# # Rescheduling the last three trips of a fused attention and gated-scan pipeline: batch 30's output projection in another PSUM bank, and tail work reordered on three engines

A Trainium2 kernel in raw Bass, reviewed for correctness before it was run.

## The reference

~~~python
import numpy as np
import jax
import jax.numpy as jnp
def _softmax(x, axis=-1):
    return jax.nn.softmax(x, axis=axis)
def _gelu(x):
    return jax.nn.gelu(x, approximate=True)
def _silu(x):
    return jax.nn.silu(x)
def _sigmoid(x):
    return jax.nn.sigmoid(x)
def _layernorm(x, axis=-1, eps=1e-05):
    m = jnp.mean(x, axis=axis, keepdims=True)
    v = jnp.var(x, axis=axis, keepdims=True)
    return (x - m) / jnp.sqrt(v + eps)
def _scatter_add(tgt, idx, src, axis=0):
    return tgt.at[idx].add(src)
def _segment_sum(src, seg, n):
    return jax.ops.segment_sum(src, seg, n)
kernel_name = 'mk_seq_preln_d1_jaxref_r8_d2fe36'
def setup_inputs(seed: int=0):
    np.random.seed(seed)
    _w = jnp.asarray
    def _L0_attn_setup():
        import jax, jax.numpy as jnp
        import numpy as np
        EPS = float(np.finfo(np.float32).eps)
        THETA = 10000.0
        def rms_norm(x, weight):
            var = jnp.mean(jnp.square(x), axis=-1, keepdims=True)
            return x * jax.lax.rsqrt(var + EPS) * weight
        def rotate_half(x):
            x1 = x[..., ::2]
            x2 = x[..., 1::2]
            return jnp.stack((-x2, x1), axis=-1).reshape(x.shape)
        def apply_rope(t):
            d = t.shape[-1]
            n = t.shape[-2]
            inv_freq = 1.0 / THETA ** (jnp.arange(0, d, 2, dtype=jnp.float32) / d)
            freqs = jnp.arange(n, dtype=jnp.float32)[:, None] * inv_freq[None, :]
            freqs = jnp.repeat(freqs, 2, axis=-1)
            cos = jnp.cos(freqs).astype(t.dtype)
            sin = jnp.sin(freqs).astype(t.dtype)
            return t * cos + rotate_half(t) * sin
        key = jax.random.key(seed)
        k1, k2, k3, k4 = jax.random.split(key, 4)
        b, n, dim = (4, 256, 128)
        heads, dim_head, n_pm = (16, 64, 4)
        dim_inner = heads * dim_head
        return {'x': jax.random.normal(k1, (b, n, dim), dtype=jnp.float32), 'norm_weight': jnp.ones((dim,), dtype=jnp.float32), 'w_qkv': jax.random.normal(k2, (3 * dim_inner, dim), dtype=jnp.float32) * dim ** (-0.5), 'w_out': jax.random.normal(k3, (dim, dim_inner), dtype=jnp.float32) * dim_inner ** (-0.5), 'persist_mem': jax.random.normal(k4, (heads, n_pm, dim_head), dtype=jnp.float32)}
    _L0_attn_in = _L0_attn_setup()
    def _L0_ffn_setup():
        import jax, jax.numpy as jnp
        import numpy as np
        from jax import lax
        T, B, I, M, O = (32, 64, 128, 128, 128)
        def _xavier(key, shape):
            fan_out, fan_in = shape
            limit = float(np.sqrt(6.0 / (fan_in + fan_out)))
            return jax.random.uniform(key, shape, jnp.float32, -limit, limit)
        key = jax.random.key(seed)
        ks = jax.random.split(key, 9)
        x = jax.random.normal(ks[0], (T, B, I), jnp.float32)
        return {'x': x, 'wf': _xavier(ks[1], (M, I)), 'uf': _xavier(ks[2], (M, M)), 'bf': jnp.zeros((M,), jnp.float32), 'wi': _xavier(ks[3], (M, I)), 'ui': _xavier(ks[4], (M, M)), 'bi': jnp.zeros((M,), jnp.float32), 'wc': _xavier(ks[5], (M, I)), 'uc': _xavier(ks[6], (M, M)), 'bc': jnp.zeros((M,), jnp.float32), 'wo': _xavier(ks[7], (O, I)), 'uo': _xavier(ks[8], (O, M)), 'bo': jnp.zeros((O,), jnp.float32), 'in_c': jnp.zeros((M,), jnp.float32)}
    _L0_ffn_in = _L0_ffn_setup()
    _d = {'L0_attn_x': _L0_attn_in['x'], 'L0_attn_norm_weight': _L0_attn_in['norm_weight'], 'L0_attn_w_qkv': _L0_attn_in['w_qkv'], 'L0_attn_w_out': _L0_attn_in['w_out'], 'L0_attn_persist_mem': _L0_attn_in['persist_mem'], 'L0_ffn_wf': _L0_ffn_in['wf'], 'L0_ffn_uf': _L0_ffn_in['uf'], 'L0_ffn_bf': _L0_ffn_in['bf'], 'L0_ffn_wi': _L0_ffn_in['wi'], 'L0_ffn_ui': _L0_ffn_in['ui'], 'L0_ffn_bi': _L0_ffn_in['bi'], 'L0_ffn_wc': _L0_ffn_in['wc'], 'L0_ffn_uc': _L0_ffn_in['uc'], 'L0_ffn_bc': _L0_ffn_in['bc'], 'L0_ffn_wo': _L0_ffn_in['wo'], 'L0_ffn_uo': _L0_ffn_in['uo'], 'L0_ffn_bo': _L0_ffn_in['bo'], 'L0_ffn_in_c': _L0_ffn_in['in_c']}
    _x0 = _d['L0_attn_x']
    _d['L0_attn_x'] = jax.random.normal(jax.random.fold_in(jax.random.key(seed), 1), (32, 256, 128), dtype=_x0.dtype)
    del _x0
    return _d
def reference(L0_attn_x, L0_attn_norm_weight, L0_attn_w_qkv, L0_attn_w_out, L0_attn_persist_mem, L0_ffn_wf, L0_ffn_uf, L0_ffn_bf, L0_ffn_wi, L0_ffn_ui, L0_ffn_bi, L0_ffn_wc, L0_ffn_uc, L0_ffn_bc, L0_ffn_wo, L0_ffn_uo, L0_ffn_bo, L0_ffn_in_c):
    def _L0_attn_ref(x, norm_weight, w_qkv, w_out, persist_mem):
        import jax, jax.numpy as jnp
        import numpy as np
        EPS = float(np.finfo(np.float32).eps)
        THETA = 10000.0
        def rms_norm(x, weight):
            var = jnp.mean(jnp.square(x), axis=-1, keepdims=True)
            return x * jax.lax.rsqrt(var + EPS) * weight
        def rotate_half(x):
            x1 = x[..., ::2]
            x2 = x[..., 1::2]
            return jnp.stack((-x2, x1), axis=-1).reshape(x.shape)
        def apply_rope(t):
            d = t.shape[-1]
            n = t.shape[-2]
            inv_freq = 1.0 / THETA ** (jnp.arange(0, d, 2, dtype=jnp.float32) / d)
            freqs = jnp.arange(n, dtype=jnp.float32)[:, None] * inv_freq[None, :]
            freqs = jnp.repeat(freqs, 2, axis=-1)
            cos = jnp.cos(freqs).astype(t.dtype)
            sin = jnp.sin(freqs).astype(t.dtype)
            return t * cos + rotate_half(t) * sin
        b, n, _ = x.shape
        heads, n_pm, dim_head = persist_mem.shape
        h = rms_norm(x, norm_weight)
        qkv = h @ w_qkv.T
        q, k, v = jnp.split(qkv, 3, axis=-1)
        def split_heads(t):
            return t.reshape(b, n, heads, dim_head).transpose(0, 2, 1, 3)
        q, k, v = (split_heads(q), split_heads(k), split_heads(v))
        q = apply_rope(q)
        k = apply_rope(k)
        pm = jnp.broadcast_to(persist_mem[None], (b, heads, n_pm, dim_head))
        k = jnp.concatenate([pm, k], axis=2)
        v = jnp.concatenate([pm, v], axis=2)
        kv_len = k.shape[2]
        scale = dim_head ** (-0.5)
        scores = jnp.einsum('bhid,bhjd->bhij', q, k) * scale
        i = jnp.arange(n)[:, None]
        j = jnp.arange(kv_len)[None, :]
        causal = j <= i + (kv_len - n)
        scores = jnp.where(causal, scores, jnp.finfo(scores.dtype).min)
        attn = jax.nn.softmax(scores, axis=-1)
        out = jnp.einsum('bhij,bhjd->bhid', attn, v)
        out = out.transpose(0, 2, 1, 3).reshape(b, n, heads * dim_head)
        return out @ w_out.T
    def _L0_ffn_ref(x, wf, uf, bf, wi, ui, bi, wc, uc, bc, wo, uo, bo, in_c):
        import jax, jax.numpy as jnp
        import numpy as np
        from jax import lax
        T, B, I, M, O = (32, 64, 128, 128, 128)
        def _xavier(key, shape):
            fan_out, fan_in = shape
            limit = float(np.sqrt(6.0 / (fan_in + fan_out)))
            return jax.random.uniform(key, shape, jnp.float32, -limit, limit)
        batch = x.shape[1]
        c0 = jnp.broadcast_to(in_c, (batch, in_c.shape[0]))
        def step(c, xt):
            ft = jax.nn.sigmoid(xt @ wf.T + c @ uf.T + bf)
            it = jax.nn.sigmoid(xt @ wi.T + c @ ui.T + bi)
            gt = jnp.tanh(xt @ wc.T + c @ uc.T + bc)
            c = ft * c + it * gt
            return (c, None)
        c_final, _ = lax.scan(step, c0, x)
        h = jnp.tanh(jnp.einsum('tbi,oi->tbo', x, wo) + c_final @ uo.T + bo)
        return h
    x = L0_attn_x
    x = x + _L0_attn_ref(_layernorm(x, axis=-1), L0_attn_norm_weight, L0_attn_w_qkv, L0_attn_w_out, L0_attn_persist_mem)
    x = x + _L0_ffn_ref(_layernorm(x, axis=-1), L0_ffn_wf, L0_ffn_uf, L0_ffn_bf, L0_ffn_wi, L0_ffn_ui, L0_ffn_bi, L0_ffn_wc, L0_ffn_uc, L0_ffn_bc, L0_ffn_wo, L0_ffn_uo, L0_ffn_bo, L0_ffn_in_c)
    return x
_drawn_inputs = setup_inputs
def setup_inputs(seed=0):
    import zlib
    import numpy as np
    out = dict(_drawn_inputs(seed))
    spreads = {'L0_attn_norm_weight': (1.0, 0.2),
     'L0_ffn_bf': (0.0, 0.661),
     'L0_ffn_bi': (0.0, 0.677),
     'L0_ffn_bc': (0.0, 0.1),
     'L0_ffn_bo': (0.0, 0.1),
     'L0_ffn_in_c': (0.0, 0.8)}
    factors = {}
    for name, (base, spread) in spreads.items():
        noise = np.random.default_rng([zlib.crc32(name.encode()), seed]).standard_normal(out[name].shape)
        drawn = base * np.exp(spread * noise) if base else spread * noise
        out[name] = jnp.asarray(drawn.astype(out[name].dtype))
    for name, factor in factors.items():
        out[name] = (out[name] * factor).astype(out[name].dtype)
    return out
~~~

## The kernel before

This version passed the check below.

Parts that the change does not touch are left out, as marked.

~~~python
import concourse.bass as bass
from concourse import mybir
from contextlib import ExitStack
NB, NT, D = 32, 256, 128
NH, DH, NPM = 16, 64, 4
DI = NH * DH
P = 128
NPAIR = NH // 2
QT = NT // P
NKEY = NT + NPM
NEND = NKEY - 2 * P
Q1 = P - NPM
QE = NT - NEND
C0 = NT - Q1 + NPM
SCOL = C0 + NT
CHUNKS = [(0, 0, C0), (1, Q1, 0)]
HB = P // 2
BLOCKS = [(0, 0, 0), (1, HB - NPM, 0), (2, P - NPM, 1), (3, P + HB - NPM, 1)]
SW0 = P + NPM
KE = NPAIR // 2 * NEND
WS = 64.0
RS = 256.0
LOWEST = -3e38
LOW_FILL = -1e30
EPS_LN = 1e-5
EPS_RMS = 1.1920928955078125e-07
GATES = 3
CONSTS_F32 = [("ident", P), ("cos", 2 * NT), ("sin", 2 * NT), ("ones_sum", 4 * 32), ("ones_end", 2 * P)]
CONSTS_CAST = [("sel_shift", NPAIR), ("ident", P), ("mask_q", SW0 + NKEY), ("mask_end", NPAIR // 2 * NEND),
# ... lines 30 to 40 left out
def build(nc, x, x_last, w_qkv_t, w_out_t, norm_w, pm_k, pm_v, ffn_w, ffn_b, bo_row, consts_f32, consts_cast,
          out):
    f32, f16, bf16 = mybir.dt.float32, mybir.dt.float16, mybir.dt.bfloat16
    ALU = mybir.AluOpType
    ACT = mybir.ActivationFunctionType
    AX = mybir.AxisListType
    C32, _ = const_slices(CONSTS_F32)
    CS, NCONST = const_slices(CONSTS_CAST)
    ctx = ExitStack()
    with ctx:
        def sb(name, shape, dt):
            return ctx.enter_context(nc.sbuf_tensor(name, shape, dt))
        def sem(name):
            return ctx.enter_context(nc.semaphore(name))
# ... lines 55 to 132 left out
        linv_dram = nc.dram_tensor("linv_scratch", [2, 32, 2, NT], f32, kind="Internal").ap()
        v_end_dram = nc.dram_tensor("v_end_scratch", [P, DI], f32, kind="Internal").ap()
        bank = [ctx.enter_context(nc.psum_tensor(f"bank{i}", [P, 512], f32)) for i in range(2)]
        ps_proj, ps_work = bank
        ps_st = ctx.enter_context(nc.psum_tensor("bank_st", [P, 2, 512], f32))
        ps_sm = ctx.enter_context(nc.psum_tensor("bank_sm", [P, 2, 512], f32))
        ps_pv = ctx.enter_context(nc.psum_tensor("bank_pv", [P, 512], f32))
        ps_sum = ctx.enter_context(nc.psum_tensor("bank_sum", [P, 512], f32))
        S = {n: sem(n) for n in (
# ... lines 142 to 144 left out
            "qk_proj qk_read swapped0 swapped1 rope_sum hi_done sm_ready max_done top_tr top_copied "
            "st_ready exp_done prob_added pv_ready raw_done sum_ready linv_done linv_stored spread0 spread1 norm_done y_ready x1_done "
            "v_ready v_done v_end sx_done sx_rstd xn_ready xt_ready xt_hi_done xt_lo_done gate_ready gate_read c_hi_done state_done "
            "end_exp end_summed end_added k_end_done lin_ready pre_done cf_ready cf_done fin_sum fin_sum_pool fin_tanh fin_out fin_out_pool stored "
            "dve_tick pool_tick dve_pro dve_s dve_h dve_b dve_c pool_h pool_b").split()}
        POOL_H = 4
# ... lines 151 to 153 left out
        FB = 2
        FIN_DVE, FIN_POOL = (0, 1, 3, 5, 6, 8, 9, 11, 12, 14, 15), (2, 4, 7, 10, 13)
        FIN_STORE = (0, 1, 3, 2, 5, 6, 4, 8, 9, 7, 11, 12, 10, 14, 13, 15)
        XCH = (0, 1, 4)
# ... lines 158 to 160 left out
        out_d = out.rearrange("b (q p) d -> p b q d", p=P)
        def at3(t, b):
            return t[:, b, :] if isinstance(b, int) else t[:, bass.ds(b, 1), :].rearrange("p o n -> p (o n)")
        def at3s(t, b, lo, hi):
            return t[:, b, lo:hi] if isinstance(b, int) else t[:, bass.ds(b, 1), lo:hi].rearrange("p o n -> p (o n)")
        def real(b):
            return not isinstance(b, int) or 0 <= b < NB
        def iterations(eng, body):
            for j in range(NB + 3):
                body(j, j % 2)
        OWN = (slice(0, 64), slice(64, 128))
        SIDE = (0, 1, 1, 0)
        def st_cols(blk):
            kb, q0, kc = BLOCKS[blk]
            first = CHUNKS[kc][2] + q0 - CHUNKS[kc][1]
            return slice(first, first + NT - q0)
        def proj_bank(j, s):
            return ps_work if j == 0 and s in (1, 3) else ps_proj
        WCH = ((0, 2), (2, 5), (5, NPAIR))
        def pairs(w, lo, hi_):
            return w[:, 0:2 * DI].rearrange("p (u n) -> p u n", u=2)[:, :, lo * P:hi_ * P]
        def fin_pre(g):
            return pre[:, FB * g:FB * g + FB, :]
        def fin_x(g):
            return x_sb[:, FB * g:FB * g + FB, :]
        def over_batches(c):
            return c.unsqueeze(1).to_broadcast([P, FB, QT * D])
        def cf_bank(i):
            return (ps_st, ps_sm)[i][:, 0, 0:NT]
        def xt_bank(cj):
            return ps_pv if cj == NB - 1 else ps_work
        def rinv_last(n):
            return (ps_st, ps_sm)[n // 2][:, n % 2, :]
        block = ctx.enter_context(nc.Block())
        @block.sync
        def _(sp):
            def const_f32(t, name):
                return sp.dma_start(t, consts_f32[:, C32[name][0]:C32[name][1]])
            def load_x(i):
                lo, hi = XCH[i], XCH[i + 1]
                sp.dma_start(x_sb[:, lo:hi, :].rearrange("p b (q d) -> p b q d", q=QT),
                             x_d[:, lo:hi, :, :]).then_inc(ld_x[i], 16)
            sp.dma_start(x_end[:, :], x_last).then_inc(S["ld_end"], 16)
            load_x(0)
# ... lines 205 to 252 left out
            def body(j, p):
                a, b, c = real(j), real(j - 1), real(j - 2)
                for s in range(NPAIR):
# ... lines 256 to 261 left out
                    if j == 1 and s == 3:
                        sp.wait_ge(S["ve_copied"], 2)
                        sp.dma_start(v_end_dram, raw[:, 1, 0:4, :].rearrange("p c n -> p (c n)")).then_inc(S["ve_stored"], 16)
                    if b and s == 3:
                        tails(j - 1, 1)
# ... lines 267 to 280 left out
        def _(pool):
            G = nc.gpsimd
# ... lines 283 to 296 left out
            def factors(n, count, base):
# ... lines 298 to 300 left out
                pool.wait_ge(S["pool_h"], base + 1)
                G.tensor_tensor(u, u, e1_e2[:, 0:n], ALU.add).then_inc(S["pool_h"], 1)
                G.tensor_tensor(sh_m[:, 0:n], sh_mv[:, 0:n, 0], minus[:, 0:n], ALU.mult).then_inc(S["pool_h"], 1)
                pool.wait_ge(S["pool_h"], base + 3)
# ... lines 305 to 309 left out
            def prob_add(bj, s):
                wait(pool, S["sum_ready"], 4 * bj + (s - 4) // 2 + 1)
                pool.wait_ge(S["exp_done"], NPAIR * bj + s + 1)
                G.tensor_tensor(prob_2[:, s % 4, :, :], prob[:, s % 4, :, 0:NT - Q1], prob[:, s % 4, :, C0 + Q1:SCOL],
                                ALU.add).then_inc(S["prob_added"], 1)
            def rope_add(j, s):
                wait(pool, S["st_ready"], NPAIR * (j - 1) + s + 1)
                pool.wait_ge(swapped[s % 2], 32 * (NPAIR // 2 * j + s // 2 + 1))
                G.tensor_tensor(qk[:, s, :].rearrange("p (u n) -> p u n", u=2)[:, :, 0:NT],
                                rope_a[:, (NPAIR * j + s) % 3, :].rearrange("p (u n) -> p u n", u=2),
                                rope_c[:, s % 2, :].rearrange("p (u n) -> p u n", u=2),
                                ALU.add).then_inc(S["rope_sum"], 1)
            def rstd(cj):
                pool.wait_ge(S["sx_done"], cj + 1)
                G.tensor_tensor(sx_b[:, :], sx_mv[:, :, 1], eps[:, 0:QT], ALU.add).then_inc(S["pool_b"], 1)
                wait(pool, S["xn_ready"], cj)
                G.tensor_tensor(sx_m[:, :], sx_mv[:, :, 0], minus[:, 0:QT], ALU.mult).then_inc(S["pool_b"], 1)
# ... lines 327 to 344 left out
            def fin_add(g):
                G.tensor_tensor(fin_pre(g), fin_pre(g), over_batches(cf[:, :]), ALU.add).then_inc(S["fin_sum_pool"], 1)
            def fin_res(g):
                pool.wait_ge(S["fin_tanh"], g + 1)
                G.tensor_tensor(fin_x(g), fin_x(g), fin_pre(g), ALU.add).then_inc(S["fin_out_pool"], 1)
            pool.wait_ge(S["cf_done"], 1)
            pool.wait_ge(S["x1_done"], NB)
            fin_add(FIN_POOL[0])
            for i in range(1, len(FIN_POOL)):
# ... lines 354 to 357 left out
        def _(act):
            A = nc.scalar
# ... lines 360 to 368 left out
            act.dma_start(f_raw, ffn_w).then_inc(S["ld_ffn"], 16)
            act.dma_start(wo_sb[:, :, :], w_out_t.rearrange("(c p) d -> p c d", p=P)).then_inc(S["ld_wo"], 16)
            def load_batch(n):
                act.dma_start(x_sb[:, n, :].rearrange("p (q d) -> p q d", q=QT), x_d[:, n, :, :]).then_inc(ld_b[n % 4], 16)
            def h_high(b, par):
                act.wait_ge(S["h_tr"], b + 1)
                wait(act, S["v_ready"], 4 * (b - 2) + 4)
                A.activation(h_hi[:, par, NPM:NKEY], ps_work[:, 0:NT], ACT.Copy, scale=nw[:, :]).then_inc(S["h_hi_done"], 1)
            h_high(0, 0)
            act.wait_ge(S["end_tr"], 1)
            A.activation(h_end[:, 0, :], ps_sum[:, 0:P], ACT.Copy, scale=nw[:, :]).then_inc(S["end_hi"], 1)
            act.wait_ge(S["ld_wv"], 16)
            cast(A.activation(w_hi[:, 2 * DI:3 * DI], w_raw[:, 2 * DI:3 * DI], ACT.Copy, scale=WS))
# ... lines 382 to 428 left out
            def copy_top(j, half):
# ... lines 430 to 433 left out
                last.then_inc(S["top_copied"], 1)
            def raw_copy(bj, par, s):
                act.wait_ge(S["pv_ready"], NPAIR * bj + s + 1)
                if s == 0:
                    wait(act, S["y_ready"], bj - 1)
                if isinstance(bj, int) and bj == 1 and s == 0:
                    act.wait_ge(S["ve_stored"], 16)
                A.activation(raw[:, par, s, :], ps_pv[:, 0:NT], ACT.Copy, scale=1.0 / RS).then_inc(S["raw_done"], 1)
            def value_copy(bj, m):
                kc, col = m % 2, m // 2 * 512
# ... lines 444 to 447 left out
            def gate_tanh_last(dj):
# ... lines 449 to 453 left out
                act.wait_ge(S["gate_ready"], 2 * dj + 2)
                A.activation(th[:, 2, :], ps_proj[:, 0:NT], ACT.Tanh, bias=bias_raw[:, 2:3],
                             scale=1.0 / WS).then_inc(S["gate_read"], 1)
                act.wait_ge(S["gate_ready"], 2 * dj + 3)
                A.activation(at3(pre, dj), ps_sum[:, NT:2 * NT], ACT.Copy).then_inc(S["pre_done"], 1)
            def gate_tanh(dj, part):
                act.wait_ge(S["gate_ready"], 2 * dj + part + 1)
                if part == 0:
                    act.wait_ge(S["state_done"], dj + 1)
                    A.activation(th[:, 0, :], ps_work[:, 0:NT], ACT.Tanh, bias=bias_half[:, 0:1], scale=0.5 / WS)
                    A.activation(th[:, 1, :], ps_work[:, NT:2 * NT], ACT.Tanh, bias=bias_half[:, 1:2],
                                 scale=0.5 / WS).then_inc(S["gate_read"], 1)
                else:
                    A.activation(th[:, 2, :], ps_work[:, 0:NT], ACT.Tanh, bias=bias_raw[:, 2:3], scale=1.0 / WS)
                    A.activation(at3(pre, dj), ps_work[:, NT:2 * NT], ACT.Copy).then_inc(S["gate_read"], 1)
            def state_high(dj):
                act.wait_ge(S["dve_s"], 3 * dj + 3)
                A.activation(c_hi[:, :], c2[:, :], ACT.Copy).then_inc(S["c_hi_done"], 1)
            def first_norm(n):
                act.wait_ge(S["h_rstd"], n + 1)
                act.wait_ge(S["h_tr"], n)
                for q in range(QT):
                    last = A.activation(xn0[:, q * D:(q + 1) * D], at3s(x_sb, n, q * D, (q + 1) * D), ACT.Identity,
                                        bias=sh_m[:, q:q + 1], scale=sh_r[:, q:q + 1])
                last.then_inc(S["h_xn"], 1)
            def second_norm(cj):
                act.wait_ge(S["sx_rstd"], cj + 1)
                wait(act, S["xt_ready"], cj)
                for q in range(QT):
                    last = A.activation(xn[:, q * D:(q + 1) * D], at3s(x_sb, cj, q * D, (q + 1) * D), ACT.Identity,
                                        bias=sx_m[:, q:q + 1], scale=sx_r[:, q:q + 1])
                last.then_inc(S["xn_ready"], 1)
            def xt_high(cj):
                act.wait_ge(S["xt_ready"], cj + 1)
                wait(act, S["gate_ready"], 2 * cj)
                A.activation(xt_hi[:, :], xt_bank(cj)[:, 0:NT], ACT.Copy).then_inc(S["xt_hi_done"], 1)
            def body(j, p):
                a, b, c, d = real(j), real(j - 1), real(j - 2), real(j - 3)
                for s in range(NPAIR):
                    if s == 3 and b:
                        copy_top(j - 1, 1)
                    if s == 7 and a:
                        copy_top(j, 0)
                    if s == 4 and real(j + 4):
                        load_batch(j + 4)
                    if s == 0 and d:
                        xt_high(j - 3)
                    if s == 1 and d and j - 3 == NB - 1:
                        gate_tanh_last(j - 3)
                    elif s in (1, 2) and d and j - 3 < NB - 1:
                        gate_tanh(j - 3, s - 1)
                    if s < 2 and j == 1:
                        end_values(s)
                    if s in (3, 4) and b:
                        value_copy(j - 1, s - 1)
                    if s == 5 and real(j + 1):
                        h_high(j + 1, 1 - p)
                    if s == 6 and a:
                        value_copy(j, 0)
                    if s == 7 and a:
                        value_copy(j, 1)
                    if s == 7 and c:
                        second_norm(j - 2)
                    if b:
                        exp(j - 1, s)
                    if s == 0 and c:
                        raw_copy(j - 2, p, NPAIR - 1)
                    if s >= 1 and b:
                        raw_copy(j - 1, 1 - p, s - 1)
                    if s == 0 and b:
                        hi(j - 1, NPAIR - 1)
                    if s >= 1 and a:
                        hi(j, s - 1)
                    if s == 1 and b:
                        end_keys(j - 1, 1)
                    if s == 6 and a:
                        end_keys(j, 0)
                    if s == 2 and real(j + 1):
                        first_norm(j + 1)
                    if s == 5 and d:
                        state_high(j - 3)
                    if j == 0 and s == 4:
                        mask_cast()
                    if isinstance(j, int) and j == 1 and s == 4:
                        late_casts()
            iterations(nc.scalar, body)
            act.wait_ge(S["cf_ready"], 2)
            A.copy(cf[:, :], cf_bank(1)).then_inc(S["cf_done"], 1)
            for g in range(NB // FB):
                if g in FIN_DVE:
                    act.wait_ge(S["fin_sum"], FIN_DVE.index(g) + 1)
                else:
                    act.wait_ge(S["fin_sum_pool"], FIN_POOL.index(g) + 1)
                A.activation(fin_pre(g), fin_pre(g), ACT.Tanh, scale=1.0 / WS).then_inc(S["fin_tanh"], 1)
        @block.vector
        def _(dve):
            V = nc.vector
# ... lines 551 to 557 left out
            def moments(src, mv, n):
                for q in range(n):
                    last = V.bn_aggr(mv[:, q, :], src[:, q, :])
                return last
            def normalise(q, src):
                return V.tensor_scalar(xn0[:, q * D:(q + 1) * D], src, sh_mv[:, q, 0:1], sh_r[:, q:q + 1],
                                       ALU.subtract, ALU.mult)
            def h_low(b, par):
                dve.wait_ge(S["h_hi_done"], b + 1)
                V.scalar_tensor_tensor(h_lo[:, par, NPM:NKEY], ps_work[:, 0:NT], nw[:, :], h_hi[:, par, NPM:NKEY],
                                       ALU.mult, ALU.subtract).then_inc(S["h_lo_done"], 1)
            V.memset(ps_sm[:, :, :], 0.0)
# ... lines 570 to 572 left out
            dve.wait_ge(ld_x[0], 16)
            V.bn_stats(sh[:, 0, :], x_sb[:, 0, 0:D])
            link(V.bn_stats(sh[:, 1, :], x_sb[:, 0, D:2 * D]))
            moments(sh, sh_mv, QT + 1).then_inc(S["h_stats"], 1)
            def w_low(i):
# ... lines 578 to 614 left out
            def maxima(j, s):
# ... lines 616 to 619 left out
                for q, c0, n in ((0, 0, SW0), (1, SW0, NKEY)):
                    for e in range(2):
                        ins = V.tensor_tensor_reduce(masked[:, e, c0:c0 + n], ps_sm[:, e, c0:c0 + n], mask_q[:, c0:c0 + n],
                                                     1.0, LOWEST, ALU.add, ALU.max,
                                                     top[:, s // 4, q, 64 * e + s:64 * e + s + 1])
                ins.then_inc(S["max_done"], 1)
            def end_sum(bj):
                dve.wait_ge(S["end_exp"], 2 * bj + 2)
                wait(dve, S["sum_ready"], 4 * bj)
                V.tensor_reduce(prob_end_sum[:, :, :], prob_end[:, bj % 2, :, :, :].rearrange("p e s q -> p e q s"), AX.X,
                                ALU.add).then_inc(S["end_summed"], 1)
            def end_add(cj, par):
                dve.wait_ge(S["raw_done"], NPAIR * cj + NPAIR)
                o = raw[:, par, :, QE:NT]
                V.scalar_tensor_tensor(o, ps_pv[:, NT:NT + NPAIR * NEND].rearrange("p (s n) -> p s n", s=NPAIR), 1.0 / RS, o,
                                       ALU.mult, ALU.add).then_inc(S["end_added"], 1)
            def invert(cj):
                dve.wait_ge(S["sum_ready"], 4 * cj + 4)
                wait(dve, S["linv_stored"], 32 * cj)
                V.reciprocal(linv[:, :], ps_sum[:, 0:NT]).then_inc(S["linv_done"], 1)
            def divide(cj, par, n):
                if n == 0:
                    dve.wait_ge(S["end_added"], cj + 1)
                o = raw[:, par, 2 * n:2 * n + 2, :]
                if cj == NB - 1:
                    dve.wait_ge(S["lin_ready"], n + 1)
                    V.tensor_tensor(o, rinv_last(n).rearrange("p (s n) -> p s n", s=2), o, ALU.mult).then_inc(S["norm_done"], 1)
                    return
                if n % 2 == 0:
                    dve.wait_ge(spread[n // 2], 32 * (cj + 1))
                V.scalar_tensor_tensor(o, rinv[:, 2 * n:2 * n + 2, :], 1.0, o, ALU.mult, ALU.mult).then_inc(S["norm_done"], 1)
            def residual(cj):
                dve.wait_ge(S["y_ready"], cj + 1)
                V.tensor_tensor(at3(x_sb, cj), ps_sum[:, NT:2 * NT], at3(x_sb, cj), ALU.add).then_inc(S["x1_done"], 1)
            def second_stats(cj):
                dve.wait_ge(S["x1_done"], cj + 1)
                hold()
                V.bn_stats(sx[:, 0, :], at3s(x_sb, cj, 0, D))
                V.bn_stats(sx[:, 1, :], at3s(x_sb, cj, D, 2 * D)).then_inc(S["dve_c"], 1)
                dve.wait_ge(S["dve_c"], cj + 1)
                wait(dve, S["sx_rstd"], cj)
                hold()
                moments(sx, sx_mv, QT).then_inc(S["sx_done"], 1)
            def first_stats(n):
                if n == 1:
                    dve.wait_ge(ld_x[1], 16)
                if n >= 4:
                    dve.wait_ge(ld_b[n % 4], 16 * (n // 4))
                dve.wait_ge(S["h_xn"], n)
                V.bn_stats(sh[:, 0, :], at3s(x_sb, n, 0, D))
                V.bn_stats(sh[:, 1, :], at3s(x_sb, n, D, 2 * D)).then_inc(S["dve_h"], 1)
                dve.wait_ge(S["dve_h"], n)
                hold()
                moments(sh, sh_mv, QT).then_inc(S["h_stats"], 1)
            def xt_low(cj):
                dve.wait_ge(S["xt_hi_done"], cj + 1)
                V.tensor_tensor(xt_lo[:, :], xt_bank(cj)[:, 0:NT], xt_hi[:, :], ALU.subtract).then_inc(S["xt_lo_done"], 1)
            def state(dj, part):
                if part == 0:
                    dve.wait_ge(S["gate_read"], 2 * dj + 2)
                    V.scalar_tensor_tensor(ga[:, :], th[:, 0, :], 1.0, c2[:, :], ALU.add, ALU.mult).then_inc(S["dve_s"], 1)
                    V.scalar_tensor_tensor(gb[:, :], th[:, 1, :], 1.0, th[:, 2, :], ALU.add, ALU.mult).then_inc(S["dve_s"], 1)
                elif part == 1:
                    dve.wait_ge(S["dve_s"], 3 * dj + 2)
                    V.scalar_tensor_tensor(c2[:, :], ga[:, :], 0.5, gb[:, :], ALU.mult, ALU.add).then_inc(S["dve_s"], 1)
                else:
                    dve.wait_ge(S["c_hi_done"], dj + 1)
                    V.scalar_tensor_tensor(c_lo[:, :], c2[:, :], 1.0, c_hi[:, :], ALU.mult,
                                           ALU.subtract).then_inc(S["state_done"], 1)
            def body(j, p):
                a, b, c, d, n = real(j), real(j - 1), real(j - 2), real(j - 3), real(j + 1)
                for s in range(NPAIR):
                    if j == 1 and s == 6:
                        scan_starts()
                    if a:
                        rotate(j, s)
                    if s == 1 and c:
                        end_add(j - 2, p)
                    if s == 0 and d:
                        xt_low(j - 3)
                    if s == 5 and c and j - 2 < NB - 1:
                        divide(j - 2, p, 2)
                        divide(j - 2, p, 3)
                    if s == 5 and n:
                        h_low(j + 1, 1 - p)
                    if s == 6 and c:
                        residual(j - 2)
                    if s < 3 and b:
                        maxima(j - 1, s + 5)
                    if s >= 3 and a:
                        maxima(j, s - 3)
                    if j == 0 and s == 5:
                        end_low()
                    if s == 0 and n:
                        first_stats(j + 1)
                    if s == 1 and c:
                        invert(j - 2)
                    if s == 3 and c and j - 2 == NB - 1:
                        divide(j - 2, p, 0)
                        divide(j - 2, p, 1)
                    if s == 3 and d:
                        state(j - 3, 0)
                    if s == 4 and c and j - 2 == NB - 1:
                        divide(j - 2, p, 2)
                        divide(j - 2, p, 3)
                    if s == 4 and c and j - 2 < NB - 1:
                        divide(j - 2, p, 0)
                        divide(j - 2, p, 1)
                    if s == 4 and d:
                        state(j - 3, 1)
                    if s == 6 and c:
                        second_stats(j - 2)
                    if s == 6 and b:
                        end_sum(j - 1)
                    if s == 6 and d:
                        state(j - 3, 2)
            iterations(nc.vector, body)
            def fin_add(g):
                V.scalar_tensor_tensor(fin_pre(g), fin_pre(g), 1.0, over_batches(cf_bank(0)), ALU.mult,
                                       ALU.add).then_inc(S["fin_sum"], 1)
            def fin_res(g):
                dve.wait_ge(S["fin_tanh"], g + 1)
                V.scalar_tensor_tensor(fin_x(g), fin_x(g), 1.0, fin_pre(g), ALU.mult, ALU.add).then_inc(S["fin_out"], 1)
            dve.wait_ge(S["cf_ready"], 1)
            fin_add(FIN_DVE[0])
            for i in range(1, len(FIN_DVE)):
                if FIN_DVE[i] == NB // FB - 1:
                    dve.wait_ge(S["pre_done"], 1)
                fin_add(FIN_DVE[i])
# ... lines 749 to 751 left out
        def _(pe):
            T = nc.tensor
# ... lines 754 to 761 left out
            pe.wait_ge(S["end_xn"], 1)
            T.transpose(ps_sum[:, 0:P], xn0[:, QT * D:(QT + 1) * D], ident_f[:, :]).then_inc(S["end_tr"], 1)
            SPLIT = [(0, 0), (0, 1), (1, 0)]
            H, W, FW = (h_hi, h_lo), (w_hi, w_lo), (f_hi, f_lo)
            def end_values(u):
                if u == 0:
                    pe.wait_ge(S["end_done"], 1)
                    pe.wait_ge(S["v_done"], 2)
                else:
                    pe.wait_ge(S["ve_copied"], 1)
                for i, (p, q) in enumerate(SPLIT):
                    last = T.matmul(ps_work[:, :], h_end[:, p, :], W[q][:, 2 * DI + u * 512:2 * DI + u * 512 + 512],
                                    start=(i == 0), stop=(i == 2))
                last.then_inc(S["ve_ready"], 1)
            def project(j, par, s):
                if s == 0:
                    pe.wait_ge(S["h_lo_done"], j + 1)
                if j == 0:
                    for i, (lo, _) in enumerate(WCH):
                        if s == lo:
                            pe.wait_ge(S["casts_dve"], i + 1)
                wait(pe, S["qk_read"], NPAIR * j + s - (1 if j == 0 and s < 5 else 0))
                for u in range(2):
                    col = u * DI + s * P
# ... lines 786 to 788 left out
                last.then_inc(S["qk_proj"], 1)
            def values(bj, par, m):
                if m == 0 and real(bj + 1):
                    pe.wait_ge(S["h_lo_done"], bj + 2)
# ... lines 793 to 882 left out
                        last = T.matmul(ps_pv[OWN[e], q0:NT], v_sb[:, kc, col:col + DH], prob[:, s % 4, e, c0:c0 + NT - q0],
                                        start=(kc == 0), stop=(kc == 1))
                if s == NPAIR - 1:
                    pe.wait_ge(S["v_end"], 32 * (bj + 1))
                    pe.wait_ge(S["end_exp"], 2 * bj + 2)
                    for e in range(2):
                        last = T.matmul(ps_pv[OWN[e], NT:NT + NPAIR * NEND], v_end[:, e * DH:e * DH + DH],
                                        prob_end[:, bj % 2, e, :, :].rearrange("p s n -> p (s n)"), start=True, stop=True)
                last.then_inc(S["pv_ready"], 1)
            def sums(bj, g):
                if g == 0:
                    wait(pe, S["linv_done"], bj)
                if g == 2:
                    wait(pe, S["x1_done"], bj)
                pe.wait_ge(S["prob_added"], NPAIR * bj + 2 * g + 2)
                for part, (q0, q1) in enumerate(((0, Q1), (Q1, NT))):
                    for r in range(4):
                        slot = (2 * g + r // 2) % 4
                        src = prob_2[:, slot, r % 2, :] if part else prob[:, slot, r % 2, C0:C0 + Q1]
                        last = T.matmul(ps_sum[32 * r:32 * r + 32, q0:q1], ones_sum[:, g, :], src,
                                        start=(g == 0 and part == 0), stop=False, skip_group_check=True)
                if g == 3:
                    pe.wait_ge(S["end_summed"], bj + 1)
                    for r in range(4):
                        last = T.matmul(ps_sum[32 * r:32 * r + 32, QE:NT], ones_end[:, r % 2, 32 * r:32 * r + 32],
                                        prob_end_sum[:, r % 2, :], start=False, stop=True, skip_group_check=True)
                last.then_inc(S["sum_ready"], 1)
            def project_out(cj, par, n):
                pe.wait_ge(S["norm_done"], 4 * cj + n + 1)
                alone = isinstance(cj, int) and cj == NB - 1
                for s in (2 * n, 2 * n + 1):
                    for q in range(QT):
                        last = T.matmul(ps_sum[:, NT + q * D:NT + (q + 1) * D], raw[:, par, s, q * P:(q + 1) * P], wo_sb[:, s, :],
                                        start=(alone and s == 0 and q == 0), stop=(s == NPAIR - 1 and q == QT - 1),
                                        skip_group_check=True)
                if n == 3:
                    last.then_inc(S["y_ready"], 1)
            def transpose_xn(j, cj):
                pe.wait_ge(S["xn_ready"], cj + 1)
                if real(j - 1):
                    pe.wait_ge(S["v_done"], 4 * (j - 1) + 2)
                elif real(j - 2):
                    pe.wait_ge(S["v_done"], 4 * (j - 2) + 4)
                else:
                    pe.wait_ge(S["gate_read"], 2 * (j - 4) + 2)
                for q in range(QT):
                    last = T.transpose(xt_bank(cj)[:, q * P:(q + 1) * P], xn[:, q * D:(q + 1) * D], ident_f[:, :])
                last.then_inc(S["xt_ready"], 1)
            def spread_last(n):
                pe.wait_ge(S["linv_done"], NB)
                for i in range(2):
                    s = 2 * n + i
# ... lines 935 to 937 left out
            def gate_bank(g):
                return (ps_work, ps_proj)[g // 2][:, (g % 2) * NT:(g % 2) * NT + NT]
            def gates_last_c(dj):
                C = (c_hi, c_lo)
# ... lines 942 to 947 left out
            def gates_last_x(dj):
                X = (xt_hi, xt_lo)
# ... lines 950 to 956 left out
                for t in range(QT):
                    for i, (p, q) in enumerate(SPLIT):
                        last = T.matmul(ps_sum[:, NT + t * D:NT + (t + 1) * D], X[p][:, t * P:(t + 1) * P],
                                        FW[q][:, 3, :], start=(i == 0), stop=(i == 2))
                last.then_inc(S["gate_ready"], 1)
            def out_bias():
                for u in range(2):
                    for t in range(QT):
                        T.matmul(cf_bank(u)[:, t * D:(t + 1) * D], bo_one[:, :], bo_sb[:, :], start=(t == 0), stop=False,
                                 skip_group_check=True)
            def out_state():
                C = (c_hi, c_lo)
                pe.wait_ge(S["state_done"], NB + 1)
                for u in range(2):
                    for t in range(QT):
# ... lines 972 to 975 left out
            def gates(j, dj, part):
                X, C = (xt_hi, xt_lo), (c_hi, c_lo)
                if part == 0:
                    pe.wait_ge(S["xt_lo_done"], dj + 1)
                    pe.wait_ge(S["state_done"], dj + 1)
                else:
                    pe.wait_ge(S["gate_read"], 2 * dj + 1)
                for g in ((0, 1), (2,))[part]:
# ... lines 984 to 992 left out
                                            FW[q][:, 3, :], start=(i == 0), stop=(i == 2))
                last.then_inc(S["gate_ready"], 1)
            def body(j, p):
                a, b, c, d = real(j), real(j - 1), real(j - 2), real(j - 3)
                for s in range(NPAIR):
                    if s == 3 and b:
                        transpose_top(j - 1, 1)
                    if s == 7 and a:
                        transpose_top(j, 0)
                    if a:
                        project(j, p, s)
                    if s == 0 and d and j - 3 == NB - 1:
                        gates_last_c(j - 3)
                        transpose_xn(j, j - 3)
                        out_bias()
                        gates_last_x(j - 3)
                        out_state()
                    elif s == 0 and d:
                        transpose_xn(j, j - 3)
                    if s in (1, 2) and d and j - 3 < NB - 1:
                        gates(j, j - 3, s - 1)
                    if s in (1, 2) and c and j - 2 == NB - 1:
                        spread_last(2 * (s - 1))
                        spread_last(2 * (s - 1) + 1)
                    if s < 2 and j == 1:
                        end_values(s)
                    if s in (3, 4) and b:
                        values(j - 1, 1 - p, s - 1)
                    if s == 5 and real(j + 1):
                        transpose_x(j + 1)
                    if s in (5, 6) and c:
                        project_out(j - 2, p, 2 * (s - 5))
                        project_out(j - 2, p, 2 * (s - 5) + 1)
                    if s == 6 and a:
                        values(j, p, 0)
                    if s == 7 and a:
                        values(j, p, 1)
                    if s < 3 and b:
                        scores_for_max(j - 1, s + 5)
                    if s >= 3 and a:
                        scores_for_max(j, s - 3)
                    if b:
                        scores_t(j - 1, s)
                    if s == 0 and c:
                        attend(j - 2, NPAIR - 1)
                    if s >= 1 and b:
                        attend(j - 1, s - 1)
                    if s == 0 and c:
                        sums(j - 2, 3)
                    if s in (2, 4, 7) and b:
                        sums(j - 1, (2, 4, 7).index(s))
                if isinstance(j, int) and j == 2:
                    pe.wait_ge(S["casts_dve"], 6)
            iterations(nc.tensor, body)
def constants():
    import numpy as np
    packed = []
    for consts in (CONSTS_F32, CONSTS_CAST):
        cols, n = const_slices(consts)
        packed.append((cols, np.zeros((P, n), np.float32)))
    def put(name, a):
        for cols, c in packed:
# ... lines 1055 to 1062 left out
    put("cos", np.concatenate([np.tile(np.cos(ang), (2, 1)) * f for f in both], axis=1))
    put("sin", np.concatenate([np.tile(np.sin(ang) * sign, (2, 1)) * f for f in both], axis=1))
# ... lines 1065 to 1095 left out
def kernel(**inputs):
# ... lines 1097 to 1120 left out
    args = [nc.dram_tensor(k, v.shape, mb.dt.from_np(v.dtype), kind="ExternalInput").ap() for k, v in arrays.items()]
    args.append(nc.dram_tensor("out", (NB, NT, D), mb.dt.float32, kind="ExternalOutput").ap())
# ... lines 1123 to 1126 left out
~~~

## The change

The change shortens the drain of the software pipeline, trips j = NB to NB + 2, where no new batch enters. Batch NB-2 accumulates its output projection in `ps_proj`, idle by then, so that the softmax sums of the last batch need not wait for its residual add. On trip NB + 1 the last batch's inversion, spread and division move ahead of batch NB-2's gates and state update. The bias matmuls of the final output are issued earlier, and the last batch's transpose goes ahead of its state matmuls.

~~~diff
--- before.py
+++ after.py
@@ -188,8 +188,10 @@
         def cf_bank(i):
             return (ps_st, ps_sm)[i][:, 0, 0:NT]
         def xt_bank(cj):
             return ps_pv if cj == NB - 1 else ps_work
+        def y_out(cj):
+            return ps_proj[:, 0:NT] if cj == NB - 2 else ps_sum[:, NT:2 * NT]
         def rinv_last(n):
             return (ps_st, ps_sm)[n // 2][:, n % 2, :]
         block = ctx.enter_context(nc.Block())
         @block.sync
@@ -495,9 +497,9 @@
                     if s == 7 and a:
                         copy_top(j, 0)
                     if s == 4 and real(j + 4):
                         load_batch(j + 4)
-                    if s == 0 and d:
+                    if s == 0 and d and j != NB + 1:
                         xt_high(j - 3)
                     if s == 1 and d and j - 3 == NB - 1:
                         gate_tanh_last(j - 3)
                     elif s in (1, 2) and d and j - 3 < NB - 1:
@@ -511,14 +513,17 @@
                     if s == 6 and a:
                         value_copy(j, 0)
                     if s == 7 and a:
                         value_copy(j, 1)
-                    if s == 7 and c:
+                    if s == 7 and c and j != NB:
                         second_norm(j - 2)
                     if b:
                         exp(j - 1, s)
                     if s == 0 and c:
                         raw_copy(j - 2, p, NPAIR - 1)
+                    if s == 0 and j == NB + 1:
+                        second_norm(j - 3)
+                        xt_high(j - 3)
                     if s >= 1 and b:
                         raw_copy(j - 1, 1 - p, s - 1)
                     if s == 0 and b:
                         hi(j - 1, NPAIR - 1)
@@ -529,9 +534,9 @@
                     if s == 6 and a:
                         end_keys(j, 0)
                     if s == 2 and real(j + 1):
                         first_norm(j + 1)
-                    if s == 5 and d:
+                    if s == (7 if j == NB + 1 else 5) and d:
                         state_high(j - 3)
                     if j == 0 and s == 4:
                         mask_cast()
                     if isinstance(j, int) and j == 1 and s == 4:
@@ -649,9 +654,9 @@
                     dve.wait_ge(spread[n // 2], 32 * (cj + 1))
                 V.scalar_tensor_tensor(o, rinv[:, 2 * n:2 * n + 2, :], 1.0, o, ALU.mult, ALU.mult).then_inc(S["norm_done"], 1)
             def residual(cj):
                 dve.wait_ge(S["y_ready"], cj + 1)
-                V.tensor_tensor(at3(x_sb, cj), ps_sum[:, NT:2 * NT], at3(x_sb, cj), ALU.add).then_inc(S["x1_done"], 1)
+                V.tensor_tensor(at3(x_sb, cj), y_out(cj), at3(x_sb, cj), ALU.add).then_inc(S["x1_done"], 1)
             def second_stats(cj):
                 dve.wait_ge(S["x1_done"], cj + 1)
                 hold()
                 V.bn_stats(sx[:, 0, :], at3s(x_sb, cj, 0, D))
@@ -694,9 +699,12 @@
                     if a:
                         rotate(j, s)
                     if s == 1 and c:
                         end_add(j - 2, p)
-                    if s == 0 and d:
+                    if s == 0 and d and j != NB + 1:
+                        xt_low(j - 3)
+                    if s == 1 and j == NB + 1:
+                        invert(j - 2)
                         xt_low(j - 3)
                     if s == 5 and c and j - 2 < NB - 1:
                         divide(j - 2, p, 2)
                         divide(j - 2, p, 3)
@@ -711,28 +719,35 @@
                     if j == 0 and s == 5:
                         end_low()
                     if s == 0 and n:
                         first_stats(j + 1)
-                    if s == 1 and c:
+                    if s == 1 and c and j <= NB:
                         invert(j - 2)
-                    if s == 3 and c and j - 2 == NB - 1:
-                        divide(j - 2, p, 0)
-                        divide(j - 2, p, 1)
-                    if s == 3 and d:
+                    if s == 3 and j == NB + 1:
+                        for n in range(4):
+                            divide(j - 2, p, n)
+                    if s == 3 and d and j != NB + 1:
                         state(j - 3, 0)
-                    if s == 4 and c and j - 2 == NB - 1:
-                        divide(j - 2, p, 2)
-                        divide(j - 2, p, 3)
+                    if s == 4 and j == NB:
+                        end_sum(j - 1)
                     if s == 4 and c and j - 2 < NB - 1:
                         divide(j - 2, p, 0)
                         divide(j - 2, p, 1)
-                    if s == 4 and d:
+                    if s == 4 and d and j != NB + 1:
                         state(j - 3, 1)
+                    if s == 5 and j == NB:
+                        state(j - 3, 2)
                     if s == 6 and c:
                         second_stats(j - 2)
-                    if s == 6 and b:
+                    if s == 6 and b and j != NB:
                         end_sum(j - 1)
-                    if s == 6 and d:
+                    if s == 6 and d and j < NB:
+                        state(j - 3, 2)
+                    if s == 7 and d and j == NB + 1:
+                        state(j - 3, 0)
+                        state(j - 3, 1)
+                        state(j - 3, 2)
+                    if s == 6 and d and j == NB + 2:
                         state(j - 3, 2)
             iterations(nc.vector, body)
             def fin_add(g):
                 V.scalar_tensor_tensor(fin_pre(g), fin_pre(g), 1.0, over_batches(cf_bank(0)), ALU.mult,
@@ -891,9 +906,9 @@
                 last.then_inc(S["pv_ready"], 1)
             def sums(bj, g):
                 if g == 0:
                     wait(pe, S["linv_done"], bj)
-                if g == 2:
+                if g == 2 and bj < NB - 1:
                     wait(pe, S["x1_done"], bj)
                 pe.wait_ge(S["prob_added"], NPAIR * bj + 2 * g + 2)
                 for part, (q0, q1) in enumerate(((0, Q1), (Q1, NT))):
                     for r in range(4):
@@ -908,12 +923,12 @@
                                         prob_end_sum[:, r % 2, :], start=False, stop=True, skip_group_check=True)
                 last.then_inc(S["sum_ready"], 1)
             def project_out(cj, par, n):
                 pe.wait_ge(S["norm_done"], 4 * cj + n + 1)
-                alone = isinstance(cj, int) and cj == NB - 1
+                alone = cj >= NB - 2
                 for s in (2 * n, 2 * n + 1):
                     for q in range(QT):
-                        last = T.matmul(ps_sum[:, NT + q * D:NT + (q + 1) * D], raw[:, par, s, q * P:(q + 1) * P], wo_sb[:, s, :],
+                        last = T.matmul(y_out(cj)[:, q * D:(q + 1) * D], raw[:, par, s, q * P:(q + 1) * P], wo_sb[:, s, :],
                                         start=(alone and s == 0 and q == 0), stop=(s == NPAIR - 1 and q == QT - 1),
                                         skip_group_check=True)
                 if n == 3:
                     last.then_inc(S["y_ready"], 1)
@@ -1001,29 +1016,33 @@
                         transpose_top(j, 0)
                     if a:
                         project(j, p, s)
                     if s == 0 and d and j - 3 == NB - 1:
+                        transpose_xn(j, j - 3)
                         gates_last_c(j - 3)
-                        transpose_xn(j, j - 3)
-                        out_bias()
                         gates_last_x(j - 3)
                         out_state()
-                    elif s == 0 and d:
+                    elif s == 0 and d and j <= NB:
                         transpose_xn(j, j - 3)
-                    if s in (1, 2) and d and j - 3 < NB - 1:
+                    if s in (1, 2) and d and j <= NB:
                         gates(j, j - 3, s - 1)
-                    if s in (1, 2) and c and j - 2 == NB - 1:
-                        spread_last(2 * (s - 1))
-                        spread_last(2 * (s - 1) + 1)
+                    if s == 1 and j == NB + 1:
+                        transpose_xn(j, j - 3)
+                        for n in range(4):
+                            spread_last(n)
+                        gates(j, j - 3, 0)
                     if s < 2 and j == 1:
                         end_values(s)
                     if s in (3, 4) and b:
                         values(j - 1, 1 - p, s - 1)
                     if s == 5 and real(j + 1):
                         transpose_x(j + 1)
-                    if s in (5, 6) and c:
+                    if s in (5, 6) and c and j != NB:
                         project_out(j - 2, p, 2 * (s - 5))
                         project_out(j - 2, p, 2 * (s - 5) + 1)
+                    if s == 6 and j == NB + 1:
+                        gates(j, j - 3, 1)
+                        out_bias()
                     if s == 6 and a:
                         values(j, p, 0)
                     if s == 7 and a:
                         values(j, p, 1)
@@ -1038,8 +1057,11 @@
                     if s >= 1 and b:
                         attend(j - 1, s - 1)
                     if s == 0 and c:
                         sums(j - 2, 3)
+                    if s in (6, 7) and j == NB:
+                        project_out(j - 2, p, 2 * (s - 6))
+                        project_out(j - 2, p, 2 * (s - 6) + 1)
                     if s in (2, 4, 7) and b:
                         sums(j - 1, (2, 4, 7).index(s))
                 if isinstance(j, int) and j == 2:
                     pe.wait_ge(S["casts_dve"], 6)
~~~

## The check

The check is the build for the chip, then a run in the instruction-level simulator with its race detector on. The run must end, and the outputs must be finite and agree with the reference within bounds. The ways it can end:

A. it passes
B. a data race: two accesses to the same memory (SBUF, PSUM or DRAM) that nothing orders, a PSUM bank conflict among them
C. a semaphore race: a wait that different increments can meet, or an increment or clear that is not ordered with a wait and can change what the wait sees
D. deadlock or hang: instructions wait on each other for ever, whether the build finds the cycle, the simulator stops, or the run times out
E. NaN or inf turns up in an output or on the way
F. wrong values: finite, but they differ from the reference by more than the check allows
G. a read of memory that was never written or still holds another tile's data, or an access out of bounds
H. the build refuses the kernel: no space, an operand or instruction that the hardware rules do not allow, or a check of the builder such as low-precision accumulation
I. the chip stops the program with an error

## The review, before the run

Here NB = 32, so the touched trips are j = 32 (b = batch 31, c = 30, d = 29), j = 33 (c = 31, d = 30) and j = 34 (d = 31).

**Least trusted: the Vector `body` at j = 33.** It begins with `a, b, c, d, n = real(j), real(j - 1), real(j - 2), real(j - 3), real(j + 1)`. In it `n` means "batch j+1 exists", and `real(34)` is False.

The new code at s = 3 is `for n in range(4): divide(j - 2, p, n)`. It sits in the same function, so it rebinds that local and leaves `n = 3` for s = 4 to 7 of this trip.

The unchanged line `if s == 5 and n: h_low(j + 1, 1 - p)` then sees a true value. It emits `h_low(34, 0)`, whose first act is `dve.wait_ge(S["h_hi_done"], b + 1)`, a wait for 35.

`h_hi_done` is raised only by `h_high`. That is called once as `h_high(0, 0)`, then under `real(j + 1)` for batches 1 to 31. The total is 32, so the wait is never met.

Behind it on the Vector queue are `residual(31)`, `second_stats(31)` and `state(30, ...)`.
- Pool's `rstd(31)` needs `sx_done` 32.
- ACT's `second_norm(31)` at s = 7 needs `sx_rstd` 32.
- PE's `transpose_xn(34, 31)` needs `xn_ready` 32.

No engine can release Vector. The other use, `if s == 0 and n: first_stats(j + 1)`, runs before the rebinding and is harmless. PE's `for n in range(4): spread_last(n)` is harmless too, because PE's `body` has no flag named `n`.

**Could something fail earlier?**
- `ps_proj` for batch 30: its last other reader is `rotate(31, 7)`. PE consumes its results in the scores of batch 31 before `project_out(30)` at s = 6, so the write should be ordered. The visible next writers, gate matmuls at j = 34, follow `xn_ready` 32.
- Accumulation start: `alone = cj >= NB - 2` starts at s = 0, q = 0. That clears the bank's bits, and q = 1 then overwrites. This is right in both banks, as the Trainium skill's PSUM page describes.
- `sums(31, 2)` without `x1_done`: batch 30's residual no longer reads `ps_sum`. `residual(29)` was covered by the wait in `sums(30, 2)`, and `invert(30)` is covered by `linv_done` 31.
- `end_sum(31)` at s = 4 waits for `end_exp` 64. The producing lines are not shown. It deadlocks only if the second half is exponentiated after ACT's `state_high(29)` at s = 5, since that waits for `state(29, 1)` behind `end_sum`. This is a smaller doubt.
- `state(29, 2)` at s = 5 waits for `c_hi_done` 30 from `state_high(29)`, which needs only `state(29, 1)` at s = 4. Safe.
- `residual(30)` waits for `y_ready` 31, now produced at PE s = 7. PE's visible waits before it need no later Vector work.
- j = 33, s = 0 and 1: ACT does `raw_copy(31, 7)`, `second_norm(30)`, `xt_high(30)`. Vector does `end_add`, `invert`, `xt_low`. PE does sums, transpose, spread, gates. Followed wait by wait, this chain has no cycle.
- `out_bias` overwrites `rinv_last(0)` and `rinv_last(2)` after PE waited for `norm_done` 128 in `project_out(31, p, 3)`. Safe.
- `gates(33, 30, 1)` waits for `gate_read` 61, which ACT raises at s = 1. Safe.

Shapes, dtypes and numerics are otherwise unchanged. The spurious `h_low` has legal operands (`par` = 0), so the build has no reason to refuse it. The run reaches it and stops there.

Chances: A 3%, B 4%, C 1%, D 89%, E 0.5%, F 1%, G 0.5%, H 0.5%, I 0.5%.

Forecast: D

## The result

The version deadlocked.

~~~text
DeadlockException: Deadlock detected!
simulate(): machine quiescent with 11 timeline(s) still parked — deadlock:
  core 0 I-12644: parked on SemWait { wait: SyncWait { sync_type: semaphore, id: 134, ant_name: Some("h_hi_done"), wait_mode: sem_ge_imm, wait_value: Some(35), wait_reg: None }, receive_overhead_ns: 7 }
  core 0 I-12646: parked on DeviceAcquire { device: Engine { engine: DVE, component: WAIT_STAGE }, role: OTHER, parts: DeviceParts { mask: 65535, mode: 0 } }
  core 0 I-12648: parked on DeviceAcquire { device: Engine { engine: DVE, component: WAIT_STAGE }, role: OTHER, parts: DeviceParts { mask: 65535, mode: 0 } }
  core 0 I-2294: parked on SemWait { wait: SyncWait { sync_type: semaphore, id: 183, ant_name: Some("fin_out"), wait_mode: sem_ge_imm, wait_value: Some(1), wait_reg: None }, receive_overhead_ns: 0 }
  core 0 I-28965: parked on SemWait { wait: SyncWait { sync_type: semaphore, id: 164, ant_name: Some("xn_ready"), wait_mode: sem_ge_imm, wait_value: Some(32), wait_reg: None }, receive_overhead_ns: 12 }
  core 0 I-4403: parked on SemWait { wait: SyncWait { sync_type: semaphore, id: 162, ant_name: Some("sx_done"), wait_mode: sem_ge_imm, wait_value: Some(32), wait_reg: None }, receive_overhead_ns: 35 }
  core 0 I-4405: parked on DeviceAcquire { device: Engine { engine: Pool, component: WAIT_STAGE }, role: OTHER, parts: DeviceParts { mask: 65535, mode: 0 } }
  core 0 I-4407: parked on DeviceAcquire { device: Engine { engine: Pool, component: WAIT_STAGE }, role: OTHER, parts: DeviceParts { mask: 65535, mode: 0 } }
  core 0 I-4409: parked on DeviceAcquire { device: Engine { engine: Pool, component: WAIT_STAGE }, role: OTHER, parts: DeviceParts { mask: 65535, mode: 0 } }
  core 0 I-4411: parked on DeviceAcquire { device: Engine { engine: Pool, component: WAIT_STAGE }, role: OTHER, parts: DeviceParts { mask: 65535, mode: 0 } }
  core 0 I-8278: parked on SemWait { wait: SyncWait { sync_type: semaphore, id: 163, ant_name: Some("sx_rstd"), wait_mode: sem_ge_imm, wait_value: Some(32), wait_reg: None }, receive_overhead_ns: 4 }
  Core 0: DVE is stuck at I-12644 (TensorScalarPtr, kernel.py:572): h_hi_done (Sem134) is 32 and must be >= 35. Everything found on this core that adds to it has run; ACT I-8029 (Activation, kernel.py:378) is the last in program order.
  Core 0: ACT is stuck at I-8278 (EventSemaphore, just before kernel.py:485): sx_rstd (Sem163) is 31 and must be >= 32. PL I-4409 (TensorTensor, kernel.py:332) would add 1, but comes 3 instructions after I-4403, where PL is stuck.
[cut]
~~~

## The repair

A later version passed the same check. Against the failing version:

~~~diff
--- before.py
+++ after.py
@@ -717,20 +717,20 @@
                     if s >= 3 and a:
                         maxima(j, s - 3)
                     if j == 0 and s == 5:
                         end_low()
                     if s == 0 and n:
                         first_stats(j + 1)
                     if s == 1 and c and j <= NB:
                         invert(j - 2)
                     if s == 3 and j == NB + 1:
-                        for n in range(4):
-                            divide(j - 2, p, n)
+                        for i in range(4):
+                            divide(j - 2, p, i)
                     if s == 3 and d and j != NB + 1:
                         state(j - 3, 0)
                     if s == 4 and j == NB:
                         end_sum(j - 1)
                     if s == 4 and c and j - 2 < NB - 1:
                         divide(j - 2, p, 0)
                         divide(j - 2, p, 1)
                     if s == 4 and d and j != NB + 1:
                         state(j - 3, 1)
@@ -1021,20 +1021,20 @@
                         gates_last_c(j - 3)
                         gates_last_x(j - 3)
                         out_state()
                     elif s == 0 and d and j <= NB:
                         transpose_xn(j, j - 3)
                     if s in (1, 2) and d and j <= NB:
                         gates(j, j - 3, s - 1)
                     if s == 1 and j == NB + 1:
                         transpose_xn(j, j - 3)
-                        for n in range(4):
-                            spread_last(n)
+                        for i in range(4):
+                            spread_last(i)
                         gates(j, j - 3, 0)
                     if s < 2 and j == 1:
                         end_values(s)
                     if s in (3, 4) and b:
                         values(j - 1, 1 - p, s - 1)
                     if s == 5 and real(j + 1):
                         transpose_x(j + 1)
                     if s in (5, 6) and c and j != NB:
                         project_out(j - 2, p, 2 * (s - 5))
~~~

## Which parts matter

Each of these was run through the same check:

- only the part of the repair at lines 726 to 727 (from `for n in range(4):`) of the failing version: passed the check
- only the part of the repair at lines 1030 to 1031 (from `for n in range(4):`) of the failing version: deadlocked, as before

## Why

**The fault.** The Vector `body` opens each trip with `a, b, c, d, n = real(j), real(j - 1), real(j - 2), real(j - 3), real(j + 1)`. In that function `n` is a flag: batch j + 1 exists. The change put these lines in the same function:

`if s == 3 and j == NB + 1:`
`for n in range(4):`
`divide(j - 2, p, n)`

A Python `for` target is an ordinary local of the function. After the loop `n` is 3, and it stays 3 for the rest of that trip.

**The arithmetic.** NB is 32, so the loop runs on trip j = 33. There `real(34)` is False, and `n` starts the trip false. At s = 3 it becomes 3. At s = 5 the old line `if s == 5 and n:` takes 3 as true and emits `h_low(j + 1, 1 - p)`, which is `h_low(34, 0)`. Its first line, `dve.wait_ge(S["h_hi_done"], b + 1)`, asks for 35.

Only `h_high` raises `h_hi_done`, by 1 a call. It is called once as `h_high(0, 0)` and then under `if s == 5 and real(j + 1):` for batches 1 to 31, which makes 32. The tool says the same: "h_hi_done (Sem134) is 32 and must be >= 35. Everything found on this core that adds to it has run". There is no cycle at the root. The wait has no producer left.

**How the others came to stand.** In Vector's code order on trip 33, the false `h_low` at s = 5 comes before `residual` and `second_stats` at s = 6. Vector waits at the first, so `second_stats(31)` never raises `sx_done` to 32.
- Pool's `rstd(31)` waits for `sx_done` 32.
- ACT's `second_norm(31)`, at s = 7 of the same trip, waits for `sx_rstd` 32, which Pool would raise.
- PE's `transpose_xn(34, 31)`, on the next trip, waits for `xn_ready` 32, which ACT would raise.

All three waits are in the listing. The wait on `fin_out` 1 depends on Vector's final section, after all trips. The waiting line is among those left out.

**The repair.** Lines 726 to 727 rename the loop variable to `i`. `n` then keeps `real(34)`, which is False, and no `h_low` is emitted for a batch that does not exist. The run with this part alone passed.

This is a cure. The four `divide` calls stay the same, and the extra instruction is gone. Dropping only the wait would have left a write to `h_lo[:, 0, ...]` from whatever `ps_work` held (not run).

Lines 1030 to 1031, the same rename around `spread_last`, have nothing to do with the failure. The run with this part alone deadlocked as before. PE's `body` unpacks `a, b, c, d` and has no flag `n`, so nothing there reads the rebound name. The rename only tidies.

**What is not settled.** All 11 parked timelines are listed, but the tool's explanation per engine after them is cut. The passing run shows that the rest of the rescheduling, such as batch 30 in `ps_proj` and the earlier `end_sum`, satisfies this check. It gives no separate proof of each ordering, and parts of the code are left out.

## On a chip

The fault would also hang a chip: the `h_low` wait for 35 is emitted into Vector's program, and nothing in the kernel raises `h_hi_done` beyond 32. The Trainium skill's page "Debugging Trainium Hangs" names unsatisfiable semaphore waits as a cause of kernel hangs, which end in the execution timeout. No run on a chip is shown.

## The review in hindsight

The review named the cause and the letter. The deciding step was to read `for n in range(4):` against the first line of the same function, and then to look for later uses of `n` in that trip. It worked out the wait value, 35, and the total of increments, 32. Both stand in the tool's message.

Its list of engines held up behind Vector also matches: Pool on `sx_done` 32, ACT on `sx_rstd` 32, PE on `xn_ready` 32. Its remark that PE's own `for n in range(4): spread_last(n)` is harmless was borne out by the run with the Vector rename alone, which passed with PE's loop unchanged.

It kept a smaller doubt about `end_sum(31)` moved to s = 4, because the lines that raise `end_exp` were not shown. The repaired version keeps that move and passed, so the doubt came to nothing in this check. No real flaw shows in the step that decided the forecast.

## What to carry to other kernels

When a loop is added inside a long Python function that emits instructions, check its variable against every name the function already holds, and follow each later use in the same trip. A flag overwritten by a loop counter can make the generator emit an instruction for a batch that does not exist. For each wait on the last trips, compare its value with the total number of increments the program issues: 35 against 32 shows the hang without any study of timing.
